# A change to a kernel

A Trainium2 kernel in raw Bass. Each change is traced through the code before it is run; then its result is given, and at the end why.

## The inputs

The reference program's inputs, by name, type and shape:

~~~text
L0_attn_x: float32 [16, 256, 128]
L0_attn_x_r: float32 [1, 1, 128]
L0_attn_x_w: float32 [1, 1, 128]
L0_attn_x_k: float32 [1, 1, 128]
L0_attn_x_v: float32 [1, 1, 128]
L0_attn_x_a: float32 [1, 1, 128]
L0_attn_x_g: float32 [1, 1, 128]
L0_attn_W_r: float32 [128, 128]
L0_attn_W_w: float32 [128, 128]
L0_attn_W_k: float32 [128, 128]
L0_attn_W_v: float32 [128, 128]
L0_attn_W_a: float32 [128, 128]
L0_attn_W_g: float32 [128, 128]
L0_attn_W_out: float32 [128, 128]
L0_attn_b_out: float32 [128]
L0_attn_gn_w: float32 [128]
L0_attn_gn_b: float32 [128]
L0_ffn_Wg: float32 [4, 128, 4]
L0_ffn_bg: float32 [4, 4]
L0_ffn_W1: float32 [4, 128, 512]
L0_ffn_b1: float32 [4, 512]
L0_ffn_W2: float32 [4, 512, 128]
L0_ffn_b2: float32 [4, 128]
~~~

## The kernel

This version passes the check below.

~~~python
import numpy as np
import concourse.bass as bass
from concourse import mybir
from contextlib import ExitStack
D = 128
SEQS, LEN = 16, 256
TOK = SEQS * LEN
E, F, R = 4, 512, 4
FT = F // D
BLK = 512
NB = TOK // BLK
TPB = BLK // D
RP = 32
RT = BLK // RP
TURNS = R * NB
STEPS = TURNS * E
PASSES = TURNS // 2
GRP, GW = 16, 8
LN_EPS = 1e-5
GN_EPS = 0.00064
RSQRT_SEED = float(0x5F3759DF)
WARM_UP = 40
SPLIT_PASSES = 3
TAIL_PASS = PASSES - 3
DMA = 16
SPLITS = 5
MIX_FROM, MIX_EVERY = 15, 7
QUADS = 4
def batch_of(k):
    return k if k < NB else NB + (k - NB) // QUADS
WG_AT = (QUADS - 1) * RP
P_R, P_W, P_K, P_V, P_A, P_G = range(6)
assert PASSES == SEQS and BLK == 2 * LEN
def mixer_gated_experts(nc, x, proj_t, mixes, wout_t, chan_vecs, wg, bg, w1, b1, w2, b2, cw_scratch, out):
    f32 = mybir.dt.float32
    f32r = mybir.dt.float32r
    i32 = mybir.dt.int32
    ALU = mybir.AluOpType
    ACT = mybir.ActivationFunctionType
    AX = mybir.AxisListType
    with ExitStack() as ctx:
        def sb(name, shape, dt=f32):
            return ctx.enter_context(nc.sbuf_tensor(name, shape, dt))
        def bank(name):
            return ctx.enter_context(nc.psum_tensor(name, [128, 512], f32))
        def sem(name):
            return ctx.enter_context(nc.semaphore(name))
        xn_t = sb("xn_t", [128, SEQS, LEN + 1])
        cur = sb("cur", [128, TOK])
        w1_hi, w1_lo = sb("w1_hi", [128, E, F], f32r), sb("w1_lo", [128, E, F], f32r)
        w2_hi, w2_lo = sb("w2_hi", [128, E * FT, D], f32r), sb("w2_lo", [128, E * FT, D], f32r)
        pj_hi, pj_lo = sb("pj_hi", [128, 6, D], f32r), sb("pj_lo", [128, 6, D], f32r)
        wo_hi, wo_lo = sb("wo_hi", [128, D], f32r), sb("wo_lo", [128, D], f32r)
        wg_c = sb("wg_c", [128, R, E])
        wg_hl = sb("wg_hl", [128, R, 2 * E], f32r)
        wg_pad = sb("wg_pad", [128, WG_AT + 128], f32r)
        b1_c = sb("b1_c", [128, E * FT])
        b2_c = sb("b2_c", [128, E])
        bg_b = sb("bg_b", [128, R * E])
        vec = sb("vec", [128, 3])
        gnw4, gnb2 = sb("gnw4", [128, 1]), sb("gnb2", [128, 1])
        mix = sb("mix", [128, 6])
        ident = sb("ident", [128, 128])
        cur_hi, cur_lo = sb("cur_hi", [128, SPLITS, BLK], f32r), sb("cur_lo", [128, SPLITS, BLK], f32r)
        g = sb("g", [128, 2, FT * BLK])
        g_hi, g_lo = sb("g_hi", [128, 2, FT * BLK], f32r), sb("g_lo", [128, 2, FT * BLK], f32r)
        tmp = sb("tmp", [128, 2, BLK])
        cw_b = sb("cw_b", [128, 2, BLK * E])
        lgt = sb("lgt", [128, RT, RP])
        lg = sb("lg", [128, RT * E])
        ahead = sb("ahead", [128, RT, E, E])
        rank = sb("rank", [128, RT * E])
        half_sel = sb("half_sel", [128, RT * E])
        sel_l = sb("sel_l", [128, RT * E])
        sel_sum = sb("sel_sum", [128, RT])
        lg_d = sb("lg_d", [128, RT * E])
        lg_th = sb("lg_th", [128, RT * E])
        cw_e = sb("cw_e", [128, E, RP])
        cw = sb("cw", [128, 2, E * RP])
        xx = sb("xx", [128, LEN])
        xm = sb("xm", [128, 2, LEN])
        xm_hi, xm_lo = sb("xm_hi", [128, 2, 2, LEN], f32r), sb("xm_lo", [128, 2, 2, LEN], f32r)
        rw, ag, kv = sb("rw", [128, 2, LEN]), sb("ag", [128, 2, LEN]), sb("kv", [128, 2, LEN])
        uk, u, dec = sb("uk", [128, LEN]), sb("u", [128, LEN]), sb("dec", [128, LEN])
        st = sb("st", [128, LEN])
        mixed = st
        gsum, gvar = sb("gsum", [128, 2 * GRP]), sb("gvar", [128, 2 * GRP])
        cen, sq = sb("cen", [128, 2 * D]), sb("sq", [128, 2 * D])
        y0, y1, yt = sb("y0", [128, 2 * GRP]), sb("y1", [128, 2 * GRP]), sb("yt", [128, 2 * GRP])
        rt, mn = sb("rt", [128, 2 * GRP]), sb("mn", [128, 2 * D])
        gn = sb("gn", [128, LEN])
        gated = gn
        go_hi, go_lo = sb("go_hi", [128, LEN], f32r), sb("go_lo", [128, LEN], f32r)
        stats = sb("stats", [128, 2 * TPB, 6])
        mean, mdif, veps, rstd = (sb(n, [128, 2 * TPB]) for n in ("mean", "mdif", "veps", "rstd"))
        th, o, xr = (sb(n, [128, 2, BLK]) for n in ("th", "o", "xr"))
        z = th
        xn_st = o
        w1_raw = g[:, 0, :].rearrange("p (e f) -> p e f", e=E)
        w2_raw = g[:, 1, :].rearrange("p (t h) -> p t h", h=D)
        proj_raw = cw_b[:, 1, 0:6 * D].rearrange("p (k j) -> p k j", k=6)
        wo_raw = cw_b[:, 1, 6 * D:7 * D]
        hb = [bank(f"h_bank{i}") for i in range(FT)]
        yb = [bank(f"y_bank{i}") for i in range(2)]
        rb = bank("r_bank")
        pb = bank("p_bank")
        x_loaded = [sem(f"x_loaded{c}") for c in range(NB)]
        w1_loaded = [sem(f"w1_loaded{e}") for e in range(E)]
        w2_loaded, mixw_loaded = sem("w2_loaded"), sem("mixw_loaded")
        gate_loaded, small_loaded = sem("gate_loaded"), sem("small_loaded")
        wg_split, gates_padded = sem("wg_split"), sem("gates_padded")
        made = sem("made")
        hi_split = sem("hi_split")
        lo_split = sem("lo_split")
        rstd_ready = sem("rstd_ready")
        xn_ready = sem("xn_ready")
        edge_zeroed, summed = sem("edge_zeroed"), sem("summed")
        cur_split = sem("cur_split")
        up_done = sem("up_done")
        gelu_done = sem("gelu_done")
        g_hi_done = sem("g_hi_done")
        g_lo_done = sem("g_lo_done")
        down_done = sem("down_done")
        combined = sem("combined")
        r_full, r_empty = sem("r_full"), sem("r_empty")
        p_full, p_empty = sem("p_full"), sem("p_empty")
        lgd_ready, lgth_ready = sem("lgd_ready"), sem("lgth_ready")
        cw_ready, cw_saved = sem("cw_ready"), sem("cw_saved")
        cwb_ready = [sem(f"cwb_ready{q}") for q in range(2)]
        xm_ready = sem("xm_ready")
        m_ready, mn_ready, go_ready = sem("m_ready"), sem("mn_ready"), sem("go_ready")
        dve_step = sem("dve_step")
        th_ready, z_ready = sem("th_ready"), sem("z_ready")
        x_again = [sem(f"x_again{q}") for q in range(2)]
        stored = [sem(f"stored{q}") for q in range(2)]
        def as_f32(ap):
            return ap.bitcast(f32)
        def norm_scale(engine, off, tiles):
            for c in tiles:
                h, t = c // TPB, c % TPB
                ins = engine.tensor_scalar(xn_st[:, h, t * D:(t + 1) * D], cur[:, off + c * D:off + (c + 1) * D],
                                           mean[:, c:c + 1], rstd[:, c:c + 1], ALU.subtract, ALU.mult)
                if t == TPB - 1:
                    ins.then_inc(xn_ready, 1)
        GATEW, SMALL, MIXW = 2, 4, 2
        J_RW, J_AG, J_KV, J_MIXED, J_MN, J_S = range(6)
        JOBS = 6
        def norming(i):
            return i < SPLIT_PASSES
        def ending(i):
            return i >= TAIL_PASS
        def routed(i):
            return SPLIT_PASSES <= i <= TAIL_PASS and i % 2 == 1
        def kinds_of(i):
            kinds = []
            if i < SPLIT_PASSES:
                kinds += ["logits_odd", "norm_even", "logits_even", "norm_odd"]
            if i == SPLIT_PASSES:
                kinds += ["logits_odd"]
            if ending(i):
                kinds += ["end_even"]
            if routed(i):
                kinds += ["logits_four"]
            if ending(i):
                kinds += ["end_odd"]
            if i == PASSES - 1:
                kinds += ["end_6"]
            return kinds
        R_BEFORE = 3
        r_jobs = {}
        for i in range(PASSES):
            for name in kinds_of(i):
                r_jobs[i, name] = R_BEFORE + len(r_jobs)
        r_jobs[PASSES - 1, "end_7"] = R_BEFORE + len(r_jobs)
        def end_job(b):
            i = TAIL_PASS + b // 2
            if i < PASSES:
                return r_jobs[i, "end_odd" if b % 2 else "end_even"]
            return r_jobs[PASSES - 1, f"end_{b}"]
        def mixers_at(s):
            return [(m, s - MIX_FROM - MIX_EVERY * m) for m in range(SEQS) if 0 <= s - MIX_FROM - MIX_EVERY * m < 8]
        def splits_at(i, t):
            if norming(i):
                return {3: (2 * i + 2,), 7: (2 * i + 3,)}.get(t, ())
            if i == SPLIT_PASSES:
                return {1: (2 * i + 2, 2 * i + 3), 3: (2 * i + 4, 2 * i + 5)}.get(t, ())
            if i <= TAIL_PASS:
                return {1: (2 * i + 4,), 3: (2 * i + 5,)}.get(t, ())
            return ()
        block = ctx.enter_context(nc.Block())
        @block.sync
        def _(sp):
            def load_x(c):
                sp.dma_start(cur[:, c * BLK:(c + 1) * BLK].rearrange("p (t d) -> p t d", t=TPB),
                             x[c * BLK:(c + 1) * BLK, :].rearrange("(t p) d -> p t d", p=128)).then_inc(x_loaded[c], DMA)
            load_x(0)
            load_x(1)
            for e in range(E):
                sp.dma_start(w1_raw[:, e, :], w1[e]).then_inc(w1_loaded[e], DMA)
            sp.dma_start(w2_raw, w2.rearrange("e (t p) h -> p (e t) h", p=128)).then_inc(w2_loaded, DMA)
            sp.dma_start(b1_c[:, :], b1).then_inc(small_loaded, DMA)
            sp.dma_start(vec[:, :], chan_vecs).then_inc(small_loaded, DMA)
            sp.dma_start(mix[:, :], mixes).then_inc(small_loaded, DMA)
            sp.dma_start(b2_c[:, :], b2).then_inc(small_loaded, DMA)
            sp.dma_start(wo_raw, wout_t).then_inc(mixw_loaded, DMA)
            sp.dma_start(proj_raw, proj_t.rearrange("d (k j) -> d k j", k=6)).then_inc(mixw_loaded, DMA)
            for c in range(2, NB):
                load_x(c)
            def spread_gates(k):
                q, n = k % 2, batch_of(k)
                row = RP * (k % QUADS if k >= NB else 0)
                sp.wait_ge(cw_ready, n + 1)
                if k >= 2:
                    sp.wait_ge(combined, 2 + E * (k - 1))
                sp.dma_start(cw_scratch[q].rearrange("p c -> (p c)").rearrange("(e t c) -> t e c", e=E, t=RT),
                             cw[row:row + RT, n % 2, :].rearrange("t (e c) -> t e c", e=E)).then_inc(cw_saved, DMA)
                sp.wait_ge(cw_saved, DMA * (k + 1))
                sp.dma_start(cw_b[:, q, :],
                             cw_scratch[q].rearrange("p c -> (p c)").partition_broadcast(128)).then_inc(cwb_ready[q], DMA)
            def load_x_again(b):
                if b >= 2:
                    sp.wait_ge(r_empty, end_job(b - 2) + 1)
                sp.dma_start(xr[:, b % 2, :].rearrange("p (t d) -> p t d", t=TPB),
                             x[b * BLK:(b + 1) * BLK, :].rearrange("(t p) d -> p t d", p=128)).then_inc(x_again[b % 2], DMA)
            def store(b):
                sp.wait_ge(r_empty, end_job(b) + 1)
                sp.dma_start(out[b * BLK:(b + 1) * BLK, :].rearrange("(t p) d -> p t d", p=128),
                             o[:, b % 2, :].rearrange("p (t d) -> p t d", t=TPB)).then_inc(stored[b % 2], DMA)
            spread_gates(0)
            for i in range(TAIL_PASS):
                spread_gates(2 * i + 1)
                spread_gates(2 * i + 2)
            for i in range(TAIL_PASS, PASSES):
                b = 2 * (i - TAIL_PASS)
                load_x_again(b)
                load_x_again(b + 1)
                spread_gates(2 * i + 1)
                store(b)
                if i < PASSES - 1:
                    spread_gates(2 * i + 2)
                else:
                    load_x_again(NB - 2)
                store(b + 1)
            load_x_again(NB - 1)
            store(NB - 2)
            store(NB - 1)
            for q in range(2):
                sp.wait_ge(stored[q], DMA * (NB // 2))
        @block.gpsimd
        def _(pool):
            pool.memset(ident[:, :], 0.0).then_inc(made, 1)
            pool.memset(ahead[:, :, :, :], 0.0).then_inc(made, 1)
            pool.wait_ge(made, 2)
            pool.affine_select(out=ident[:, :], in_=ident[:, :], compare_op=ALU.not_equal, fill=1.0,
                               base=0, pattern=[[-1, 128]], channel_multiplier=1).then_inc(made, 1)
            pool.memset(cw_e[:, :, :], 0.0).then_inc(gates_padded, 1)
            pool.memset(xn_t[:, :, 0:1], 0.0).then_inc(edge_zeroed, 1)
            for e in range(E):
                pool.wait_ge(hi_split, e + 1)
                nc.gpsimd.tensor_tensor(w1_lo[:, e, :], w1_raw[:, e, :], as_f32(w1_hi[:, e, :]),
                                        ALU.subtract).then_inc(lo_split, 1)
            for e in range(E):
                h = slice(e * FT, (e + 1) * FT)
                pool.wait_ge(hi_split, E + e + 1)
                nc.gpsimd.tensor_tensor(w2_lo[:, h, :], w2_raw[:, h, :], as_f32(w2_hi[:, h, :]),
                                        ALU.subtract).then_inc(lo_split, 1)
            pool.wait_ge(hi_split, 2 * E + 2)
            nc.gpsimd.tensor_tensor(wo_lo[:, :], wo_raw, as_f32(wo_hi[:, :]), ALU.subtract).then_inc(lo_split, 1)
            nc.gpsimd.tensor_tensor(pj_lo[:, :, :], proj_raw, as_f32(pj_hi[:, :, :]), ALU.subtract).then_inc(lo_split, 1)
            for i in range(PASSES):
                for t in range(8):
                    s = 8 * i + t
                    if norming(i) and (1 if i > 0 else 3) <= t <= 4:
                        pool.wait_ge(rstd_ready, i + 2)
                        if t >= 3:
                            pool.wait_ge(xn_ready, 2 * i + 3)
                        norm_scale(nc.gpsimd, (i + 1) * (2 * BLK), (2 * t - 2, 2 * t - 1))
                    pool.wait_ge(combined, s + 3)
                    if s > 0:
                        pool.wait_ge(summed, DMA * s)
                    pool.dma_start(cur[:, s // E % NB * BLK:(s // E % NB + 1) * BLK], tmp[:, t % 2, :],
                                   accum_op=ALU.add).then_inc(summed, DMA)
        @block.scalar
        def _(act):
            act.dma_start(wg_c[:, :, :], wg.rearrange("d (r e) -> d r e", r=R)).then_inc(gate_loaded, DMA)
            act.dma_start(bg_b[:, :], bg.partition_broadcast(128)).then_inc(gate_loaded, DMA)
            act.wait_ge(made, 3)
            nc.scalar.activation(th[:, 0, 0:1], ident[:, 0:1], ACT.Gelu_apprx_tanh)
            for e in range(E):
                act.wait_ge(w1_loaded[e], DMA)
                nc.scalar.activation(w1_hi[:, e, :], w1_raw[:, e, :], ACT.Copy).then_inc(hi_split, 1)
            def router_tanh(k):
                n, p = batch_of(k), slice(0, RP if k < NB else QUADS * RP)
                act.wait_ge(lgd_ready, n + 1)
                nc.scalar.activation(lg_th[p, :], lg_d[p, :], ACT.Tanh).then_inc(lgth_ready, 1)
            def hidden(s1, e, gb, between=None):
                if s1 == 0:
                    act.wait_ge(lo_split, E)
                else:
                    act.wait_ge(down_done, s1)
                for half in range(2):
                    for ft in (2 * half, 2 * half + 1):
                        act.wait_ge(up_done, 4 * s1 + ft + 1)
                        nc.scalar.activation(g[:, gb, ft * BLK:(ft + 1) * BLK], hb[ft][:, :], ACT.Gelu_apprx_tanh,
                                             bias=b1_c[:, e * FT + ft:e * FT + ft + 1]).then_inc(gelu_done, 1)
                    act.wait_ge(gelu_done, 4 * s1 + 2 * half + 2)
                    h = slice(half * FT * BLK // 2, (half + 1) * FT * BLK // 2)
                    nc.scalar.activation(g_hi[:, gb, h], g[:, gb, h], ACT.Copy).then_inc(g_hi_done, 1)
                    if half == 0 and between is not None:
                        between()
            def take_rw(m):
                act.wait_ge(p_full, JOBS * m + J_RW + 1)
                nc.scalar.activation(rw[:, :, :], pb[:, :].rearrange("p (a t) -> p a t", a=2), ACT.Tanh,
                                     scale=0.5).then_inc(p_empty, 1)
            def take_ag(m):
                act.wait_ge(p_full, JOBS * m + J_AG + 1)
                nc.scalar.activation(ag[:, :, :], pb[:, :].rearrange("p (a t) -> p a t", a=2), ACT.Tanh,
                                     scale=0.5).then_inc(p_empty, 1)
            def take_kv(m):
                act.wait_ge(p_full, JOBS * m + J_KV + 1)
                nc.scalar.activation(kv[:, 0, :], pb[:, 0:LEN], ACT.Tanh)
                nc.scalar.activation(kv[:, 1, :], pb[:, LEN:2 * LEN], ACT.Copy).then_inc(p_empty, 1)
            def take_s(m):
                act.wait_ge(p_full, JOBS * m + J_S + 1)
                nc.scalar.activation(xn_t[:, m, 1:LEN + 1], pb[:, 0:LEN],
                                     ACT.Identity, bias=vec[:, 2:3]).then_inc(p_empty, 1)
            TAKES = {1: take_rw, 2: take_ag, 3: take_kv, 7: take_s}
            def one_pass(i):
                between = {}
                if i <= SPLIT_PASSES:
                    between[2] = lambda: router_tanh(2 * i + 1)
                if norming(i) or routed(i):
                    between[6] = lambda: router_tanh(2 * i + 2)
                if ending(i):
                    b = 2 * (i - TAIL_PASS)
                    between[0] = lambda: end_tanh(b)
                    between[4] = lambda: end_tanh(b + 1)
                if i == PASSES - 1:
                    between[6] = lambda: end_tanh(NB - 2)
                for t in range(8):
                    for m, stage in mixers_at(8 * i + t):
                        if stage in TAKES:
                            TAKES[stage](m)
                    if 8 * i + t + 1 < STEPS:
                        hidden(8 * i + t + 1, (t + 1) % 4, (t + 1) % 2, between.get(t))
            def end_tanh(b):
                act.wait_ge(summed, DMA * (STEPS - E * (NB - b - 1)))
                if b >= 2:
                    act.wait_ge(r_full, end_job(b - 2) + 1)
                nc.scalar.activation(th[:, b % 2, :], cur[:, b * BLK:(b + 1) * BLK], ACT.Tanh,
                                     scale=0.5).then_inc(th_ready, 1)
            act.wait_ge(w2_loaded, DMA)
            for e in range(E):
                h = slice(e * FT, (e + 1) * FT)
                nc.scalar.activation(w2_hi[:, h, :], w2_raw[:, h, :], ACT.Copy).then_inc(hi_split, 1)
            act.wait_ge(mixw_loaded, DMA * MIXW)
            nc.scalar.activation(wo_hi[:, :], wo_raw, ACT.Copy).then_inc(hi_split, 1)
            nc.scalar.activation(pj_hi[:, :, :], proj_raw, ACT.Copy).then_inc(hi_split, 1)
            router_tanh(0)
            act.wait_ge(small_loaded, DMA * SMALL)
            hidden(0, 0, 0)
            act.wait_ge(lo_split, 2 * E)
            for i in range(PASSES):
                one_pass(i)
            end_tanh(NB - 1)
        @block.vector
        def _(dve):
            class Own:
                n = 0
            def link(ins):
                Own.n += 1
                ins.then_inc(dve_step, 1)
                dve.wait_ge(dve_step, Own.n)
            def inverse_root(v, n, out):
                a, b, t = y0[:, 0:n], y1[:, 0:n], yt[:, 0:n]
                link(nc.vector.tensor_scalar(a.bitcast(i32), v.bitcast(i32), -0.5, RSQRT_SEED, ALU.mult, ALU.add))
                for target in (b, a, out):
                    link(nc.vector.tensor_tensor(t, a, a, ALU.mult))
                    link(nc.vector.scalar_tensor_tensor(out=t, in0=t, scalar=-0.5, in1=v, op0=ALU.mult, op1=ALU.mult))
                    last = nc.vector.scalar_tensor_tensor(out=target, in0=t, scalar=1.5, in1=a, op0=ALU.add, op1=ALU.mult)
                    if target is not out:
                        link(last)
                    a = target
                return last
            def norm_stats(off, loaded=None):
                for t in range(2 * TPB):
                    if loaded is not None and t % TPB == 0:
                        dve.wait_ge(loaded[t // TPB], DMA)
                    last = nc.vector.bn_stats(stats[:, t, :], cur[:, off + t * D:off + (t + 1) * D])
                link(last)
                mean_a, sq_a, mean_b, sq_b = (stats[:, :, n] for n in (1, 2, 4, 5))
                nc.vector.tensor_tensor(mean[:, :], mean_a, mean_b, ALU.add)
                link(nc.vector.tensor_tensor(mdif[:, :], mean_a, mean_b, ALU.subtract))
                nc.vector.tensor_scalar(mean[:, :], mean[:, :], 0.5, None, ALU.mult)
                nc.vector.tensor_tensor(veps[:, :], sq_a, sq_b, ALU.add)
                link(nc.vector.tensor_tensor(mdif[:, :], mdif[:, :], mdif[:, :], ALU.mult))
                link(nc.vector.tensor_scalar(veps[:, :], veps[:, :], 1.0 / D, LN_EPS, ALU.mult, ALU.add))
                link(nc.vector.scalar_tensor_tensor(out=veps[:, :], in0=mdif[:, :], scalar=0.25, in1=veps[:, :],
                                                    op0=ALU.mult, op1=ALU.add))
            def norm_root():
                inverse_root(veps[:, :], 2 * TPB, rstd[:, :]).then_inc(rstd_ready, 1)
            def store_block(seq, off, job):
                dve.wait_ge(r_full, job + 1)
                dve.wait_ge(edge_zeroed, 1)
                xb = xn_t[:, seq:seq + 2, 1:LEN + 1]
                nc.vector.tensor_scalar(xb, rb[:, :].rearrange("p (b t) -> p b t", b=2), 1.0, None,
                                        ALU.mult).then_inc(r_empty, 1)
                dve.wait_ge(r_empty, job + 1)
                link(nc.vector.tensor_scalar(cur[:, off:off + BLK].rearrange("p (b t) -> p b t", b=2), xb, 1.0, None,
                                             ALU.mult))
            def split_cur(k):
                off, q = k % NB * BLK, k % SPLITS
                if k >= NB:
                    dve.wait_ge(summed, DMA * E * (k - NB + 1))
                if k >= SPLITS:
                    dve.wait_ge(up_done, E * FT * (k - SPLITS + 1))
                if k == 0 or k % NB == QUADS - 1 and k > NB:
                    nc.vector.tensor_scalar(wg_pad[:, WG_AT:WG_AT + 2 * E], as_f32(wg_hl[:, k // NB, :]), 1.0, None,
                                            ALU.mult)
                nc.vector.tensor_scalar(cur_hi[:, q, :], cur[:, off:off + BLK], 1.0, None, ALU.mult).then_inc(cur_split, 1)
                dve.wait_ge(cur_split, 2 * k + 1)
                nc.vector.tensor_tensor(cur_lo[:, q, :], cur[:, off:off + BLK], as_f32(cur_hi[:, q, :]),
                                        ALU.subtract).then_inc(cur_split, 1)
            def router_scores(k, job):
                n, p, rnd = batch_of(k), slice(0, RP if k < NB else QUADS * RP), k // NB
                rows = p.stop
                l3 = lg[p, :].rearrange("p (t e) -> p t e", e=E)
                bg3 = bg_b[p, rnd * E:(rnd + 1) * E].unsqueeze(1).to_broadcast([rows, RT, E])
                dve.wait_ge(r_full, job + 1)
                nc.vector.transpose(lgt[p, :, :].rearrange("p t c -> p (t c)"), rb[p, :]).then_inc(r_empty, 1)
                dve.wait_ge(r_empty, job + 1)
                link(nc.vector.tensor_tensor(l3, lgt[p, :, 0:E], lgt[p, :, E:2 * E], ALU.add))
                link(nc.vector.tensor_tensor(l3, l3, bg3, ALU.add))
                for e in range(E):
                    if e > 0:
                        last = nc.vector.tensor_tensor(ahead[p, :, e, 0:e], l3[:, :, 0:e],
                                                       l3[:, :, e:e + 1].to_broadcast([rows, RT, e]), ALU.is_ge)
                    if e < E - 1:
                        nc.vector.tensor_tensor(ahead[p, :, e, e + 1:E], l3[:, :, e + 1:E],
                                                l3[:, :, e:e + 1].to_broadcast([rows, RT, E - 1 - e]), ALU.is_gt)
                link(last)
                link(nc.vector.tensor_reduce(rank[p, :], ahead[p, :, :, :].rearrange("p t a b -> p (t a) b"), AX.X, ALU.add))
                nc.vector.tensor_scalar(half_sel[p, :], rank[p, :], 1.5, 0.5, ALU.is_lt, ALU.mult)
                link(nc.vector.scalar_tensor_tensor(out=sel_l[p, :], in0=rank[p, :], scalar=1.5, in1=lg[p, :],
                                                    op0=ALU.is_lt, op1=ALU.mult))
                link(nc.vector.tensor_reduce(sel_sum[p, :], sel_l[p, :].rearrange("p (t e) -> p t e", e=E), AX.X, ALU.add))
                nc.vector.scalar_tensor_tensor(out=lg_d[p, :].rearrange("p (t e) -> p t e", e=E),
                                               in0=sel_sum[p, :].unsqueeze(2).to_broadcast([rows, RT, E]), scalar=-0.5,
                                               in1=l3, op0=ALU.mult, op1=ALU.add).then_inc(lgd_ready, 1)
            def router_gates(k):
                n, p = batch_of(k), slice(0, RP if k < NB else QUADS * RP)
                dve.wait_ge(lgth_ready, n + 1)
                link(nc.vector.scalar_tensor_tensor(out=cw_e[p, :, 0:RT].rearrange("p e t -> p t e"),
                                                    in0=lg_th[p, :].rearrange("p (t e) -> p t e", e=E), scalar=1.0,
                                                    in1=half_sel[p, :].rearrange("p (t e) -> p t e", e=E),
                                                    op0=ALU.add, op1=ALU.mult))
                if n >= 2:
                    dve.wait_ge(cw_saved, DMA * (n - 1 if n < NB + 2 else NB + QUADS * (n - 1 - NB)))
                nc.vector.transpose(cw[p, n % 2, :], cw_e[p, :, :].rearrange("p e t -> p (e t)")).then_inc(cw_ready, 1)
            def g_low_part(s1, gb):
                for half in range(2):
                    dve.wait_ge(g_hi_done, 2 * s1 + half + 1)
                    h = slice(half * FT * BLK // 2, (half + 1) * FT * BLK // 2)
                    nc.vector.tensor_tensor(g_lo[:, gb, h], g[:, gb, h], as_f32(g_hi[:, gb, h]),
                                            ALU.subtract).then_inc(g_lo_done, 1)
            def combine(i, t):
                s, q, e = 8 * i + t, t // 4, t % 4
                dve.wait_ge(down_done, s + 2)
                if e == 0:
                    dve.wait_ge(cwb_ready[q], DMA * (i + 1))
                if s >= 2:
                    dve.wait_ge(summed, DMA * (s - 1))
                nc.vector.scalar_tensor_tensor(out=tmp[:, t % 2, :], in0=yb[t % 2][:, :], scalar=b2_c[:, e:e + 1],
                                               in1=cw_b[:, q, e * BLK:(e + 1) * BLK],
                                               op0=ALU.add, op1=ALU.mult).then_inc(combined, 1)
            norm_stats(0, x_loaded)
            norm_root()
            dve.wait_ge(rstd_ready, 1)
            norm_scale(nc.vector, 0, range(2 * TPB))
            dve.wait_ge(gate_loaded, DMA * GATEW)
            nc.vector.tensor_scalar(wg_hl[:, :, 0:E], wg_c[:, :, :], 1.0, None, ALU.mult).then_inc(wg_split, 1)
            dve.wait_ge(wg_split, 1)
            nc.vector.tensor_tensor(wg_hl[:, :, E:2 * E], wg_c[:, :, :], as_f32(wg_hl[:, :, 0:E]),
                                    ALU.subtract).then_inc(wg_split, 1)
            dve.wait_ge(wg_split, 2)
            dve.wait_ge(r_full, 1)
            nc.vector.tensor_scalar(cur[:, 0:BLK], rb[:, :], 1.0, None, ALU.mult).then_inc(r_empty, 1)
            dve.wait_ge(r_empty, 1)
            split_cur(0)
            dve.wait_ge(edge_zeroed, 1)
            nc.vector.tensor_scalar(xn_t[:, 0:2, 1:LEN + 1], cur[:, 0:BLK].rearrange("p (b t) -> p b t", b=2), 1.0,
                                    None, ALU.mult)
            dve.wait_ge(made, 3)
            router_scores(0, 1)
            dve.wait_ge(gates_padded, 1)
            router_gates(0)
            dve.wait_ge(small_loaded, DMA * SMALL)
            nc.vector.tensor_scalar(gnw4[:, :], vec[:, 0:1], 0.25, None, ALU.mult)
            nc.vector.tensor_scalar(gnb2[:, :], vec[:, 1:2], 0.5, None, ALU.mult).then_inc(combined, 2)
            g_low_part(0, 0)
            store_block(2, BLK, 2)
            split_cur(1)
            for off, width in ((0, WG_AT), (WG_AT + 2 * E, 128 - 2 * E)):
                nc.vector.tensor_scalar(wg_pad[:, off:off + width], ident[:, 0:width], 0.0, None, ALU.mult)
            for c in range(2, NB):
                dve.wait_ge(x_loaded[c], DMA)
            def mixer_input(i, job, kinds):
                xs = xn_t[:, i, :]
                if job == 0:
                    link(nc.vector.tensor_tensor(xx[:, :], xs[:, 0:LEN], xs[:, 1:LEN + 1], ALU.subtract))
                else:
                    dve.wait_ge(xm_ready, 6 * i + 2 * job)
                for n, k in enumerate(kinds):
                    last = nc.vector.scalar_tensor_tensor(out=xm[:, n, :], in0=xx[:, :], scalar=mix[:, k:k + 1],
                                                          in1=xs[:, 1:LEN + 1], op0=ALU.mult, op1=ALU.add)
                link(last)
                b = job % 2
                if job == 2:
                    dve.wait_ge(p_full, JOBS * i + J_RW + 1)
                nc.vector.tensor_scalar(xm_hi[:, b, :, :], xm[:, :, :], 1.0, None, ALU.mult).then_inc(xm_ready, 1)
                dve.wait_ge(xm_ready, 6 * i + 2 * job + 1)
                nc.vector.tensor_tensor(xm_lo[:, b, :, :], xm[:, :, :], as_f32(xm_hi[:, b, :, :]),
                                        ALU.subtract).then_inc(xm_ready, 1)
            def mixer_scan(i):
                dve.wait_ge(p_empty, JOBS * i + J_KV + 1)
                nc.vector.tensor_scalar(dec[:, :], rw[:, 1, :], -0.5, 0.5, ALU.mult, ALU.add)
                link(nc.vector.scalar_tensor_tensor(out=uk[:, :], in0=ag[:, 0, :], scalar=1.0, in1=kv[:, 0, :],
                                                    op0=ALU.add, op1=ALU.mult))
                link(nc.vector.scalar_tensor_tensor(out=u[:, :], in0=uk[:, :], scalar=0.5, in1=kv[:, 1, :],
                                                    op0=ALU.mult, op1=ALU.mult))
                link(nc.vector.tensor_tensor_scan(st[:, :], dec[:, :], u[:, :], 0.0, ALU.mult, ALU.add))
                nc.vector.scalar_tensor_tensor(out=mixed[:, :], in0=rw[:, 0, :], scalar=1.0, in1=st[:, :],
                                               op0=ALU.add, op1=ALU.mult).then_inc(m_ready, 1)
            def mixer_norm(i):
                dve.wait_ge(p_full, JOBS * i + J_MIXED + 1)
                m3 = pb[:, 0:2 * D].rearrange("p (g c) -> p g c", c=GW)
                link(nc.vector.tensor_reduce(gsum[:, :], m3, AX.X, ALU.add))
                nc.vector.scalar_tensor_tensor(out=cen[:, :].rearrange("p (g c) -> p g c", c=GW),
                                               in0=gsum[:, :].unsqueeze(2).to_broadcast([128, 2 * GRP, GW]),
                                               scalar=-1.0 / GW, in1=m3, op0=ALU.mult, op1=ALU.add).then_inc(p_empty, 1)
                dve.wait_ge(p_empty, JOBS * i + J_MIXED + 1)
                link(nc.vector.tensor_tensor(sq[:, :], cen[:, :], cen[:, :], ALU.mult))
                link(nc.vector.tensor_reduce(gvar[:, :], sq[:, :].rearrange("p (g c) -> p g c", c=GW), AX.X, ALU.add))
                link(nc.vector.tensor_scalar(gvar[:, :], gvar[:, :], 1.0 / (4 * GW), GN_EPS, ALU.mult, ALU.add))
                link(inverse_root(gvar[:, :], 2 * GRP, rt[:, :]))
                nc.vector.tensor_tensor(mn[:, :].rearrange("p (g c) -> p g c", c=GW),
                                        cen[:, :].rearrange("p (g c) -> p g c", c=GW),
                                        rt[:, :].unsqueeze(2).to_broadcast([128, 2 * GRP, GW]),
                                        ALU.mult).then_inc(mn_ready, 1)
            def mixer_gate(i):
                dve.wait_ge(p_full, JOBS * i + J_MN + 1)
                nc.vector.tensor_scalar(gn[:, :], pb[:, 0:LEN], gnw4[:, :], gnb2[:, :], ALU.mult,
                                        ALU.add).then_inc(p_empty, 1)
                dve.wait_ge(p_empty, JOBS * i + J_MN + 1)
                link(nc.vector.scalar_tensor_tensor(out=gated[:, :], in0=ag[:, 1, :], scalar=1.0, in1=gn[:, :],
                                                    op0=ALU.add, op1=ALU.mult))
                nc.vector.tensor_scalar(go_hi[:, :], gated[:, :], 1.0, None, ALU.mult).then_inc(go_ready, 1)
                dve.wait_ge(go_ready, 2 * i + 1)
                nc.vector.tensor_tensor(go_lo[:, :], gated[:, :], as_f32(go_hi[:, :]), ALU.subtract).then_inc(go_ready, 1)
            def end_product(b):
                q = b % 2
                dve.wait_ge(th_ready, b + 1)
                link(nc.vector.scalar_tensor_tensor(out=th[:, q, :], in0=th[:, q, :], scalar=1.0,
                                                    in1=cur[:, b * BLK:(b + 1) * BLK], op0=ALU.add, op1=ALU.mult))
                nc.vector.scalar_tensor_tensor(out=z[:, q, :].rearrange("p (b t) -> p b t", b=2),
                                               in0=th[:, q, :].rearrange("p (b t) -> p b t", b=2), scalar=0.5,
                                               in1=xn_t[:, 2 * b:2 * b + 2, 1:LEN + 1], op0=ALU.mult,
                                               op1=ALU.mult).then_inc(z_ready, 1)
            def end_output(b, job):
                q = b % 2
                dve.wait_ge(r_full, job + 1)
                dve.wait_ge(x_again[q], DMA * (b // 2 + 1))
                if b >= 2:
                    dve.wait_ge(stored[q], DMA * (b // 2))
                nc.vector.tensor_tensor(o[:, q, :], rb[:, :], xr[:, q, :], ALU.add).then_inc(r_empty, 1)
            def one_pass(i):
                b = 2 * (i - TAIL_PASS)
                for t in range(8):
                    s = 8 * i + t
                    for m, stage in mixers_at(s):
                        if stage == 0:
                            mixer_input(m, 0, (P_R, P_W))
                        elif stage == 1:
                            mixer_input(m, 1, (P_A, P_G))
                        elif stage == 2:
                            mixer_input(m, 2, (P_K, P_V))
                        elif stage == 3:
                            mixer_scan(m)
                        elif stage == 4:
                            mixer_norm(m)
                        elif stage == 6:
                            mixer_gate(m)
                    if t == 0:
                        if i == 0:
                            norm_stats(2 * BLK)
                        elif norming(i):
                            norm_root()
                    elif t == 1:
                        if ending(i):
                            end_product(b)
                    elif t == 2:
                        if i == 0:
                            norm_root()
                            dve.wait_ge(rstd_ready, 2)
                            norm_scale(nc.vector, 2 * BLK, range(TPB))
                    elif t == 3:
                        if ending(i):
                            end_output(b, r_jobs[i, "end_even"])
                        if norming(i):
                            store_block(4 * i + 4, i * (2 * BLK) + 2 * BLK, r_jobs[i, "norm_even"])
                    elif t == 5:
                        if ending(i):
                            end_product(b + 1)
                    elif t == 6:
                        if i + 1 < SPLIT_PASSES:
                            dve.wait_ge(xn_ready, 2 * i + 4)
                            norm_stats((i + 2) * (2 * BLK))
                    elif t == 7:
                        if norming(i):
                            store_block(4 * i + 6, i * (2 * BLK) + 3 * BLK, r_jobs[i, "norm_odd"])
                        if ending(i):
                            end_output(b + 1, r_jobs[i, "end_odd"])
                        if i == PASSES - 1:
                            end_product(NB - 2)
                    for k in splits_at(i, t):
                        split_cur(k)
                    if s + 1 < STEPS:
                        g_low_part(s + 1, (t + 1) % 2)
                    if t == 1 and i <= SPLIT_PASSES:
                        router_scores(2 * i + 1, r_jobs[i, "logits_odd"])
                    elif t == 2 and i <= SPLIT_PASSES:
                        router_gates(2 * i + 1)
                    elif t == 5 and norming(i):
                        router_scores(2 * i + 2, r_jobs[i, "logits_even"])
                    elif t == 5 and routed(i):
                        router_scores(2 * i + 2, r_jobs[i, "logits_four"])
                    elif t == 6 and (norming(i) or routed(i)):
                        router_gates(2 * i + 2)
                    combine(i, t)
            for i in range(PASSES):
                one_pass(i)
            end_output(NB - 2, end_job(NB - 2))
            dve.wait_ge(p_empty, JOBS * PASSES)
            end_product(NB - 1)
            end_output(NB - 1, end_job(NB - 1))
        @block.tensor
        def _(pe):
            def mm3(out_ap, w_hi, w_lo, v_hi, v_lo, start=True, stop=True):
                nc.tensor.matmul(out_ap, w_hi, v_lo, start=start, stop=False)
                nc.tensor.matmul(out_ap, w_lo, v_hi, start=False, stop=False)
                return nc.tensor.matmul(out_ap, w_hi, v_hi, start=False, stop=stop)
            def turn(job, src, tiles, ready, count, first=False):
                pe.wait_ge(ready, count)
                if not first:
                    pe.wait_ge(r_empty, job)
                for t in range(tiles):
                    ins = nc.tensor.transpose(rb[:, t * D:(t + 1) * D], src[:, t * D:(t + 1) * D], ident[:, :])
                    if first and t == 0:
                        ins.then_inc(down_done, 1)
                ins.then_inc(r_full, 1)
            def turn_mixer(i, job, src, ready):
                pe.wait_ge(ready, i + 1)
                pe.wait_ge(p_empty, JOBS * i + job)
                for t in range(2):
                    ins = nc.tensor.transpose(pb[:, t * D:(t + 1) * D], src[:, t * D:(t + 1) * D], ident[:, :])
                ins.then_inc(p_full, 1)
            def up(s1, e, q, split):
                first = s1 == 0
                if split is not None:
                    pe.wait_ge(cur_split, split)
                for ft in range(FT):
                    if not first:
                        pe.wait_ge(gelu_done, 4 * s1 + ft - 3)
                    w = slice(ft * D, (ft + 1) * D)
                    mm3(hb[ft][:, :], w1_hi[:, e, w], w1_lo[:, e, w], cur_hi[:, q, :], cur_lo[:, q, :]).then_inc(up_done, 1)
            def down(s, e, b):
                pe.wait_ge(combined, s + 1)
                for ft in range(FT):
                    if ft % 2 == 0:
                        pe.wait_ge(g_hi_done, 2 * s + ft // 2 + 1)
                    hi = g_hi[:, b, ft * BLK:(ft + 1) * BLK]
                    nc.tensor.matmul(yb[b][:, :], w2_hi[:, e * FT + ft, :], hi, start=(ft == 0), stop=False)
                    nc.tensor.matmul(yb[b][:, :], w2_lo[:, e * FT + ft, :], hi, start=False, stop=False)
                for ft in range(FT):
                    if ft % 2 == 0:
                        pe.wait_ge(g_lo_done, 2 * s + ft // 2 + 1)
                    last = nc.tensor.matmul(yb[b][:, :], w2_hi[:, e * FT + ft, :], g_lo[:, b, ft * BLK:(ft + 1) * BLK],
                                            start=False, stop=(ft == FT - 1))
                last.then_inc(down_done, 1)
            def logits_one(k, job):
                pe.wait_ge(cur_split, 2 * (k + 1))
                pe.wait_ge(r_empty, job)
                w = wg_pad[:, WG_AT:WG_AT + 2 * E]
                nc.tensor.matmul(rb[0:2 * E, :], w, cur_lo[:, k % SPLITS, :], start=True, stop=False)
                nc.tensor.matmul(rb[0:2 * E, :], w, cur_hi[:, k % SPLITS, :], start=False, stop=True).then_inc(r_full, 1)
            def logits_four(k, job):
                pe.wait_ge(r_empty, job)
                for n in range(QUADS):
                    pe.wait_ge(cur_split, 2 * (k + n + 1))
                    w = wg_pad[:, WG_AT - RP * n:WG_AT - RP * n + 128]
                    q = (k + n) % SPLITS
                    nc.tensor.matmul(rb[:, :], w, cur_lo[:, q, :], start=(n == 0), stop=False)
                    last = nc.tensor.matmul(rb[:, :], w, cur_hi[:, q, :], start=False, stop=(n == QUADS - 1))
                last.then_inc(r_full, 1)
            def project(i, job, kinds):
                pe.wait_ge(xm_ready, 6 * i + 2 * job + 2)
                if i + job > 0:
                    pe.wait_ge(p_empty, JOBS * i + job)
                for n, k in enumerate(kinds):
                    last = mm3(pb[:, n * LEN:(n + 1) * LEN], pj_hi[:, k, :], pj_lo[:, k, :],
                               xm_hi[:, job % 2, n, :], xm_lo[:, job % 2, n, :])
                last.then_inc(p_full, 1)
            def one_pass(i):
                b = 2 * (i - TAIL_PASS)
                for t in range(8):
                    s1 = 8 * i + t + 1
                    if s1 < STEPS:
                        k = s1 // E
                        up(s1, s1 % E, k % SPLITS, 2 * (k + 1) if s1 % E == 0 else None)
                    if norming(i) and t == 3:
                        turn(r_jobs[i, "norm_even"], xn_st[:, 0, :], TPB, xn_ready, 2 * i + 3)
                    if norming(i) and t == 7:
                        turn(r_jobs[i, "norm_odd"], xn_st[:, 1, :], TPB, xn_ready, 2 * i + 4)
                    down(8 * i + t, t % 4, t % 2)
                    if t == 0 and i <= SPLIT_PASSES:
                        logits_one(2 * i + 1, r_jobs[i, "logits_odd"])
                    elif t == 4 and norming(i):
                        logits_one(2 * i + 2, r_jobs[i, "logits_even"])
                    elif t == 4 and routed(i):
                        logits_four(2 * i + 2, r_jobs[i, "logits_four"])
                    for m, stage in mixers_at(8 * i + t):
                        if stage == 0:
                            project(m, 0, (P_R, P_W))
                        elif stage == 1:
                            project(m, 1, (P_A, P_G))
                        elif stage == 2:
                            project(m, 2, (P_K, P_V))
                        elif stage == 3:
                            turn_mixer(m, J_MIXED, mixed, m_ready)
                        elif stage == 5:
                            turn_mixer(m, J_MN, mn, mn_ready)
                        elif stage == 6:
                            pe.wait_ge(go_ready, 2 * m + 2)
                            pe.wait_ge(p_empty, JOBS * m + J_S)
                            mm3(pb[:, 0:LEN], wo_hi[:, :], wo_lo[:, :], go_hi[:, :], go_lo[:, :]).then_inc(p_full, 1)
                    if t == 2 and ending(i):
                        turn(r_jobs[i, "end_even"], z[:, 0, :], TPB, z_ready, b + 1)
                    elif t == 6 and ending(i):
                        turn(r_jobs[i, "end_odd"], z[:, 1, :], TPB, z_ready, b + 2)
                    elif t == 7 and i == PASSES - 1:
                        turn(r_jobs[i, "end_6"], z[:, 0, :], TPB, z_ready, NB - 1)
            pe.wait_ge(made, 3)
            for _ in range(WARM_UP):
                nc.tensor.transpose(pb[:, 0:D], ident[:, :], ident[:, :])
            turn(0, xn_st[:, 0, :], TPB, xn_ready, 1, first=True)
            logits_one(0, 1)
            pe.wait_ge(lo_split, 1)
            up(0, 0, 0, 2)
            turn(2, xn_st[:, 1, :], TPB, xn_ready, 2)
            pe.wait_ge(lo_split, 2 * E + 2)
            for i in range(PASSES):
                one_pass(i)
            turn(end_job(NB - 1), z[:, 1, :], TPB, z_ready, NB)
def kernel(**inputs):
    import concourse.bacc as _bacc
    from concourse.bass_utils import run_bass_kernel_spmd as _run
    a = {k: np.asarray(v) for k, v in inputs.items()}
    kinds = "rwkvag"
    host = {
        "x": a["L0_attn_x"].reshape(TOK, D),
        "proj_t": np.concatenate([a[f"L0_attn_W_{k}"].T for k in kinds], axis=1),
        "mixes": np.stack([a[f"L0_attn_x_{k}"].reshape(D) for k in kinds], axis=1),
        "wout_t": a["L0_attn_W_out"].T,
        "chan_vecs": np.stack([a["L0_attn_gn_w"], a["L0_attn_gn_b"], a["L0_attn_b_out"]], axis=1),
        "wg": a["L0_ffn_Wg"].transpose(1, 0, 2).reshape(D, R * E),
        "bg": a["L0_ffn_bg"].reshape(R * E),
        "w1": a["L0_ffn_W1"],
        "b1": a["L0_ffn_b1"].reshape(E * FT, D).T,
        "w2": a["L0_ffn_W2"],
        "b2": a["L0_ffn_b2"].T,
    }
    nc = _bacc.Bacc("TRN2", target_bir_lowering=False, num_devices=1)
    arrays, args = {}, []
    for name, v in host.items():
        v = np.ascontiguousarray(v)
        arrays[f"in_{name}"] = v
        args.append(nc.dram_tensor(f"in_{name}", v.shape, mybir.dt.from_np(v.dtype), kind="ExternalInput").ap())
    scratch = nc.dram_tensor("cw_scratch", (2, RP, RT * E), mybir.dt.float32, kind="Internal").ap()
    out = nc.dram_tensor("out_0", (TOK, D), mybir.dt.float32, kind="ExternalOutput").ap()
    mixer_gated_experts(nc, *args, scratch, out)
    r = _run(nc, [arrays], core_ids=[0])
    return r.results[0]["out_0"].reshape(SEQS, LEN, D)
~~~

## The check

Each version is built for the chip and then run in the instruction-level simulator with its race detector on. The run must end, and the outputs must be finite and agree with the reference within bounds. A version can fail by a data race, a semaphore race, a deadlock, NaN or inf, wrong values, a read of memory that it has not written, or a refusal by the build. The simulator fills memory that was never written with NaN and refuses most reads of bytes that still belong to an earlier tile.

## Change 1, to the kernel above

~~~diff
--- before.py
+++ after.py
@@ -327,6 +327,10 @@
             TAKES = {1: take_rw, 2: take_ag, 3: take_kv, 7: take_s}
             def one_pass(i):
                 between = {}
+                for t in range(8):
+                    highs = [k for k in splits_at(i, t) if k >= NB]
+                    if highs:
+                        between[t] = lambda highs=highs: [cur_high(k) for k in highs]
                 if i <= SPLIT_PASSES:
                     between[2] = lambda: router_tanh(2 * i + 1)
                 if norming(i) or routed(i):
@@ -343,6 +347,12 @@
                             TAKES[stage](m)
                     if 8 * i + t + 1 < STEPS:
                         hidden(8 * i + t + 1, (t + 1) % 4, (t + 1) % 2, between.get(t))
+            def cur_high(k):
+                off, q = k % NB * BLK, k % SPLITS
+                act.wait_ge(summed, DMA * E * (k - NB + 1))
+                act.wait_ge(up_done, E * FT * (k - SPLITS + 1))
+                act.wait_ge(cur_split, 2 * k)
+                nc.scalar.activation(cur_hi[:, q, :], cur[:, off:off + BLK], ACT.Copy).then_inc(cur_split, 1)
             def end_tanh(b):
                 act.wait_ge(summed, DMA * (STEPS - E * (NB - b - 1)))
                 if b >= 2:
@@ -417,7 +427,9 @@
                 if k == 0 or k % NB == QUADS - 1 and k > NB:
                     nc.vector.tensor_scalar(wg_pad[:, WG_AT:WG_AT + 2 * E], as_f32(wg_hl[:, k // NB, :]), 1.0, None,
                                             ALU.mult)
-                nc.vector.tensor_scalar(cur_hi[:, q, :], cur[:, off:off + BLK], 1.0, None, ALU.mult).then_inc(cur_split, 1)
+                if k < NB:
+                    nc.vector.tensor_scalar(cur_hi[:, q, :], cur[:, off:off + BLK], 1.0, None,
+                                            ALU.mult).then_inc(cur_split, 1)
                 dve.wait_ge(cur_split, 2 * k + 1)
                 nc.vector.tensor_tensor(cur_lo[:, q, :], cur[:, off:off + BLK], as_f32(cur_hi[:, q, :]),
                                         ALU.subtract).then_inc(cur_split, 1)
@@ -623,9 +635,13 @@
                         if i == PASSES - 1:
                             end_product(NB - 2)
                     for k in splits_at(i, t):
-                        split_cur(k)
+                        if k < NB:
+                            split_cur(k)
                     if s + 1 < STEPS:
                         g_low_part(s + 1, (t + 1) % 2)
+                    for k in splits_at(i, t):
+                        if k >= NB:
+                            split_cur(k)
                     if t == 1 and i <= SPLIT_PASSES:
                         router_scores(2 * i + 1, r_jobs[i, "logits_odd"])
                     elif t == 2 and i <= SPLIT_PASSES:
~~~

### Trace

1. The hunks in order.
 - Hunk 1, ACT `one_pass`: fills `between[t]` with a lambda running `cur_high(k)` for each k >= NB in `splits_at(i, t)`.
 - Hunk 2, ACT: new `cur_high(k)`, with waits on `summed`, `up_done` and `cur_split`, a read of `cur`, a write of `cur_hi[:, k % 5, :]` and an increment of `cur_split`.
 - Hunk 3, DVE `split_cur`: the `cur_hi` write and its increment remain only for k < 8.
 - Hunk 4, DVE `one_pass`: for k >= 8 `split_cur(k)` moves from before `g_low_part(s + 1, ...)` to after it.

2. Constants. NB = 8, PASSES = 16, STEPS = 128, SPLIT_PASSES = 3, TAIL_PASS = 13, SPLITS = 5. `splits_at` gives, for i = 0, 1, 2, t = 3 -> 2i+2 and t = 7 -> 2i+3, so k = 2..7. At i = 3 it gives t = 1 -> (8, 9) and t = 3 -> (10, 11). For i = 4..13 it gives t = 1 -> 2i+4 and t = 3 -> 2i+5, ending with k = 30 and 31. New behaviour therefore starts at pass 3, t = 1, and two of its trips carry a pair of blocks.

3. Does a later assignment overwrite a `between` entry? The new keys are 1 and 3. The later ones are `between[2]`, `between[6]`, `between[0]` and `between[4]`. The keys are disjoint, and `highs=highs` binds the list per iteration, so nothing is lost. `cur_high` is a local name defined before `one_pass(i)` is called. Closed.

4. Is the new ACT instruction legal? It copies fp32 SBUF to an f32r SBUF tensor with `ACT.Copy`, [128, 512], the same form as `g_hi[:, gb, h]` from `g`. No PSUM operand and no new allocation are involved. The Trainium skill's ScalarE page lists a plain copy among what this engine does. Closed.

5. Are the data waits of `cur_high` reachable? For k = 8 and 9 at i = 3, t = 1 (s = 25): `summed` >= 64 and 128, meaning steps 3 and 7 have been accumulated, which is long past. `up_done` >= 16*4 = 64 and 80, meaning up steps through 15 and 19, also past. For k = 2i+5 at t = 3, `up_done` >= 16*(2i+1) covers up steps through 8i+3. The enclosing `hidden(8i+4, ...)` has already waited for `up_done` of step 8i+4. Those two waits close.

6. What does `cur_split` hold on arrival? Every k adds two: k = 0 and 1 in the DVE prologue, k = 2..7 in passes 0 to 2, with k = 7 at pass 2, t = 7. The value reaches 16 before pass 3's new code. The only increments are the two in `split_cur` and the one in `cur_high`. So `cur_high(8)`, waiting for 2k = 16, is satisfied and takes the count to 17.

7. Who raises it to 18? `cur_high(9)` executes `act.wait_ge(cur_split, 2 * k)` with 18. The eighteenth increment is the `cur_lo` subtraction of `split_cur(8)` on DVE. On ACT both calls sit in one lambda, `[cur_high(k) for k in highs]`, so `cur_high(9)` follows `cur_high(8)` with nothing between.

8. Where on ACT does that lambda run? At i = 3, t = 1 the call is `hidden(26, 2, 0, between.get(1))`. Its order is: gelu for ft 0 and 1; the `g_hi` copy for half 0, taking `g_hi_done` to 2*26+1 = 53; then `if half == 0 and between is not None: between()`; then gelu for ft 2 and 3 and the `g_hi` copy for half 1, taking `g_hi_done` to 54. ACT's own stream therefore cannot deliver `g_hi_done` = 54 until `cur_high(9)` has got past its wait.

9. Where on DVE does `split_cur(8)` sit? At i = 3, t = 1 the first split loop now skips 8 and 9 because `if k < NB` is false. Then comes `g_low_part(26, 0)`, which for half 1 runs `dve.wait_ge(g_hi_done, 2 * s1 + half + 1)`, that is 54. Only after that does the second loop call `split_cur(8)`. In the order before the change, `split_cur(8)` and `split_cur(9)` preceded this wait.

10. Does the loop close? DVE waits for `g_hi_done` >= 54, which needs ACT's second `g_hi` copy of step 26. ACT waits for `cur_split` >= 18, which needs DVE's `split_cur(8)` after that wait. Could another instruction break it? `g_hi_done` is incremented only in `hidden`, at most to 53 by then. `cur_split` is held at 17. The wait instructions stand in each engine's own stream, so neither stream passes its wait, and the Trainium skill states that the ScalarE and VectorE queues are strict FIFO. The cycle has two engines, and it does not depend on timing.

11. Does anything fail before this? Passes 0 to 2 have only k < 8, for which `split_cur` keeps its place and its `cur_hi` write, and no `between` entry is added. Through `cur_high(8)`, reuse of slot 8 % 5 = 3, last used by k = 3, is guarded by `up_done` >= 64, which covers step 15, the last up of turn 3. Its other reader is the logits matmuls of k = 3. Logits 3 runs at pass 1, t = 0, and PE issues later up matmuls after it. The skill has MATMULs complete in program order, and ACT has by then waited for `up_done` of step 26. The slot is free. The bytes of `cur` in block 0 are final through `summed` >= 64, and the next accumulation into that block belongs to step 32, not yet reached.

12. Does the shared semaphore `cur_split` give a race earlier? ACT's increment to 17 follows a wait for 16, and DVE's next increment follows a wait for 2*8+1 = 17. The alternation is strictly ordered, and PE waits only on even counts. No earlier semaphore race appears.

13. The remaining trips, briefly. Pass 3, t = 3 has the same shape with k = 10 and 11. From pass 4 on a trip carries one block, and `cur_high(k)` needs only `split_cur(k-1)` from an earlier trip, so those would not lock. They are never reached. The moved `wg_pad` write for k = 11 is likewise behind the stall.

14. Weighing. One fault is certain on every schedule and is met first: at pass 3, t = 1, ACT stops before `cur_high(9)` on `cur_split` >= 18 while DVE stops in `g_low_part(26, 0)` on `g_hi_done` >= 54. PE and the other queues then starve behind them. The forecast is a deadlock, with no wrong data written before it.

Verdict before the run: it deadlocks (chance of passing: 2 in 100).

### Result

The version deadlocked.

~~~text
DeadlockException: Deadlock detected!
simulate(): machine quiescent with 22 timeline(s) still parked — deadlock:
  core 0 I-105: parked on SemWait { wait: SyncWait { sync_type: semaphore, id: 138, ant_name: Some("cw_ready"), wait_mode: sem_ge_imm, wait_value: Some(8), wait_reg: None }, receive_overhead_ns: 0 }
  core 0 I-1115: parked on SemWait { wait: SyncWait { sync_type: semaphore, id: 125, ant_name: Some("cur_split"), wait_mode: sem_ge_imm, wait_value: Some(18), wait_reg: None }, receive_overhead_ns: 8 }
  core 0 I-3434: parked on SemWait { wait: SyncWait { sync_type: semaphore, id: 128, ant_name: Some("g_hi_done"), wait_mode: sem_ge_imm, wait_value: Some(54), wait_reg: None }, receive_overhead_ns: 7 }
  core 0 I-401: parked on SemWait { wait: SyncWait { sync_type: semaphore, id: 131, ant_name: Some("combined"), wait_mode: sem_ge_imm, wait_value: Some(28), wait_reg: None }, receive_overhead_ns: 8 }
  core 0 I-6646: parked on SemWait { wait: SyncWait { sync_type: semaphore, id: 127, ant_name: Some("gelu_done"), wait_mode: sem_ge_imm, wait_value: Some(107), wait_reg: None }, receive_overhead_ns: 29 }
[cut]
~~~

## Trying a fix

Steps 7 to 10 of the trace found this fault. I-1115, parked on `cur_split` >= 18, is the second `cur_high` of the pair; I-3434, parked on `g_hi_done` >= 54, is `g_low_part(26, 0)` on DVE. The three other printed waits are starvation behind them. The message is cut after five entries.

~~~diff
--- before.py
+++ after.py
@@ -117,4 +117,5 @@
         edge_zeroed, summed = sem("edge_zeroed"), sem("summed")
         cur_split = sem("cur_split")
+        high_split = sem("high_split")
         up_done = sem("up_done")
         gelu_done = sem("gelu_done")
@@ -352,6 +353,5 @@
                 act.wait_ge(summed, DMA * E * (k - NB + 1))
                 act.wait_ge(up_done, E * FT * (k - SPLITS + 1))
-                act.wait_ge(cur_split, 2 * k)
-                nc.scalar.activation(cur_hi[:, q, :], cur[:, off:off + BLK], ACT.Copy).then_inc(cur_split, 1)
+                nc.scalar.activation(cur_hi[:, q, :], cur[:, off:off + BLK], ACT.Copy).then_inc(high_split, 1)
             def end_tanh(b):
                 act.wait_ge(summed, DMA * (STEPS - E * (NB - b - 1)))
@@ -431,7 +431,10 @@
                     nc.vector.tensor_scalar(cur_hi[:, q, :], cur[:, off:off + BLK], 1.0, None,
                                             ALU.mult).then_inc(cur_split, 1)
-                dve.wait_ge(cur_split, 2 * k + 1)
+                if k < NB:
+                    dve.wait_ge(cur_split, 2 * k + 1)
+                else:
+                    dve.wait_ge(high_split, k - NB + 1)
                 nc.vector.tensor_tensor(cur_lo[:, q, :], cur[:, off:off + BLK], as_f32(cur_hi[:, q, :]),
-                                        ALU.subtract).then_inc(cur_split, 1)
+                                        ALU.subtract).then_inc(cur_split, 1 if k < NB else 2)
             def router_scores(k, job):
                 n, p, rnd = batch_of(k), slice(0, RP if k < NB else QUADS * RP), k // NB
@@ -712,6 +715,6 @@
             def logits_four(k, job):
                 pe.wait_ge(r_empty, job)
+                pe.wait_ge(cur_split, 2 * (k + QUADS))
                 for n in range(QUADS):
-                    pe.wait_ge(cur_split, 2 * (k + n + 1))
                     w = wg_pad[:, WG_AT - RP * n:WG_AT - RP * n + 128]
                     q = (k + n) % SPLITS
~~~

ACT no longer waits for a DVE low part, so `g_hi_done` reaches 54; a low part adds two, so PE's even counts hold. The deadlock hid a race: with `split_cur(11)` behind `g_low_part(28, 0)`, `g_lo_done` no longer orders the `wg_pad` write before `logits_four`, whose first wait was only 18. Waiting for all four blocks first closes it. Slot reuse stays under `up_done`. The remaining risk is an overlooked ordering in later passes. Chance of passing: 90 in 100.

The patched version passed the check.

The run confirms that the patched version ends with matching outputs and no reported race; it was not run on a chip. The separate `high_split` count cures the deadlock and keeps both the ACT copy and the late low part. The wait for all four blocks in `logits_four` gives up starting the first block's logits before the fourth is split. No run tested that hunk alone, so its need rests on the code and is not proven by a run.

## Why change 1 failed

The deciding rule comes from the code: each engine's stream stops at an unmet wait, and here each producer stood behind the other's wait. In the passing kernel DVE owned both increments of `cur_split`, ahead of its wait in `g_low_part`.

The second fault, read from the code and shown by no run, needs another rule: an operand must be written before the first read that is meant to see it. Before the change, `split_cur` with its `wg_pad` write stood ahead of `g_low_part(s + 1, ...)`, and `down` waits for that call's `g_lo_done` before `logits_four`. Moving `split_cur` took this order away. The same holds at k = 19 and 27.

A chip would hang too (not run), since the cycle depends on no timing.

The trace in hindsight. Steps 7 to 10 decided it: they found both waits of the cycle and the order of both streams. One step is false. Step 11 says of slot 3 "Its other reader is the logits matmuls of k = 3". DVE's `cur_lo` subtraction in `split_cur(3)` also reads `cur_hi[:, 3, :]`. The `cur_split` >= 16 wait covers it, so the conclusion stands. In the patched version, which drops ACT's wait on `cur_split`, `up_done` covers it, because PE waits for the low part before those `up` matmuls. Step 13 leaves the moved `wg_pad` write for k = 11 behind the stall and does not ask what orders it against `logits_four` once the stall is gone. The later trips were not reached in the failing run; the patched version ran through them.

To carry over. When an alternating counter's increments are divided between two engines, run the trip that handles two items at once, and check that each wait's producer does not stand behind a wait on work that the blocked engine has yet to issue. When a call is moved past a wait or a signal, check every write inside it for a reader that the old order protected.
